# A change to a kernel

A Trainium2 kernel in raw Bass. Each change is traced through the code before it is run; then its result is given, and at the end why.

## The inputs

The reference program's inputs, by name, type and shape:

~~~text
x: float32 [256, 512]
src: int32 [4096]
dst: int32 [4096]
edge_weight: float32 [4096]
L0_gnn_W: float32 [512, 512]
L0_gnn_b: float32 [512]
L0_gnn_diffusion_weights: float32 [4]
L0_ffn_gw1: float32 [512, 256]
L0_ffn_gb1: float32 [256]
L0_ffn_gw2: float32 [256, 8]
L0_ffn_gb2: float32 [8]
L0_ffn_we1: float32 [8, 512, 1024]
L0_ffn_be1: float32 [8, 1024]
L0_ffn_we2: float32 [8, 1024, 512]
L0_ffn_be2: float32 [8, 512]
L1_gnn_weight: float32 [512, 512]
L1_gnn_bias: float32 [512]
L1_ffn_Wr: float32 [8, 512]
L1_ffn_W1: float32 [8, 64, 512]
L1_ffn_W2: float32 [8, 512, 64]
L2_gnn_alpha: float32 [1]
L2_gnn_beta: float32 [1]
L2_gnn_sigma: float32 [1]
L2_ffn_Wg: float32 [512, 16]
L2_ffn_bg: float32 [16]
L2_ffn_We: float32 [16, 512, 512]
L2_ffn_be: float32 [16, 512]
L3_gnn_W: float32 [512, 1024]
L3_gnn_b: float32 [512]
L3_ffn_Wr: float32 [512, 8]
L3_ffn_br: float32 [8]
L3_ffn_W1: float32 [8, 512, 64]
L3_ffn_b1: float32 [8, 64]
L3_ffn_W2: float32 [8, 64, 512]
L3_ffn_b2: float32 [8, 512]
~~~

## The kernel

This version passes the check below. Parts that the changes do not touch are left out, as marked.

~~~python
from contextlib import ExitStack
import concourse.bass as bass
from concourse import mybir
ALU = mybir.AluOpType
ACT = mybir.ActivationFunctionType
F32 = mybir.dt.float32
F32R = mybir.dt.float32r
BF16 = mybir.dt.bfloat16
I32 = mybir.dt.int32
U32 = mybir.dt.uint32
AX_X = mybir.AxisListType.X
P = 128
N = 256
NT = N // P
D = 512
DC = D // P
EDGES = 4096
EC = EDGES // P
EU = 4
HU = 8
EXPERTS = 8
H0 = 1024
HC = H0 // P
LN_EPS = 1e-5
NORM_FLOOR = 1e-12
DIFFUSION_STEPS = 3
SMOOTH_STEPS = 10
GATES2 = 16
def build(nc, x, src, dst, edge_weight, L0_gnn_W, L0_gnn_b, L0_gnn_diffusion_weights, L0_ffn_gw1, L0_ffn_gb1,
# ... lines 30 to 33 left out
    with ExitStack() as ctx:
        def sb(name, shape, dt=F32):
            return ctx.enter_context(nc.sbuf_tensor(name, shape, dt))
        sems = {}
        def sig(name):
            if name not in sems:
                sems[name] = ctx.enter_context(nc.semaphore(name))
            return sems[name]
# ... lines 42 to 44 left out
        GIVEN = {
# ... lines 46 to 55 left out
        def at(stage, name, n):
            given = GIVEN[name]
            return sig(name), n + sum(k for s, k in given.items() if every.index(s) < every.index(stage))
        X = sb("X", [P, NT, D])
# ... lines 60 to 65 left out
        other = halves[:, 1]
        cur = sb("cur", [P, NT, D])
        acc = sb("acc", [P, NT, D])
# ... lines 69 to 89 left out
        spread = sb("spread", [EXPERTS, D])
        edge_i = sb("edge_i", [P, 2, EC], I32)
        edge_f = sb("edge_f", [P, 2, EC])
        ew = sb("ew", [P, EC])
        ew_hi = sb("ew_hi", [P, EC], F32R)
        ew_lo = sb("ew_lo", [P, EC])
        hot_sr = sb("hot_sr", [P, EU, N], F32R)
        hot_dw = sb("hot_dw", [P, EU, 2 * N], F32R)
        cnt = sb("cnt", [P, NT, N])
        adj = sb("adj", [P, NT, N])
        adj_sum = sb("adj_sum", [P, NT])
        adj_inv = sb("adj_inv", [P, NT])
        adj_last = sb("adj_last", [P, NT])
        wgt = sb("wgt", [P, NT, N])
        wgtT = sb("wgtT", [P, NT, N])
        mean_w = sb("mean_w", [P, NT, N])
        deg_inv = sb("deg_inv", [P, N])
        diff_w = sb("diff_w", [P, DIFFUSION_STEPS + 1])
        bias_rows = sb("bias_rows", [70, P])
        bias_cols = sb("bias_cols", [P, 70])
        gb2_b = sb("gb2_b", [P, EXPERTS])
        br_b = sb("br_b", [P, EXPERTS])
        bg_b = sb("bg_b", [P, GATES2])
        be2_sb = sb("be2_sb", [EXPERTS, D])
        b2_sb = sb("b2_sb", [EXPERTS, D])
        b0_b = sb("b0_b", [P, D])
# ... lines 116 to 138 left out
        cw = sb("cw", [P, NT, EXPERTS])
        cwT = sb("cwT", [EXPERTS, N])
        chosen = sb("chosen", [P, NT, EXPERTS], BF16)
        slot = sb("slot", [P, NT, EXPERTS])
        before = sb("before", [P, 4, 4 + EXPERTS])
        plan = sb("plan", [P, 2, EXPERTS], I32)
        off_diag = sb("off_diag", [P, NT, N])
        norm_diag = sb("norm_diag", [P, NT, P])
        cross = supT[:, 0:2, :]
        sim = supT[:, 2:4, :]
        sup = sb("sup", [P, NT, N])
        loopT = sb("loopT", [P, NT, N])
        loop = sb("loop", [P, NT, N])
        loopTs = sb("loopTs", [P, NT, N])
        twoT = sb("twoT", [P, NT, N])
        sc = sb("sc", [P, 16])
        norm = sb("norm", [P, NT])
        r2 = sb("r2", [P, NT])
        rb = sb("rb", [P, NT])
        meanT = sb("meanT", [P, DC])
        pick = sb("pick", [P, 8], U32)
        w0 = sb("w0", [P, DC, D])
# ... lines 161 to 170 left out
        hot_s, hot_d = hots[:, 0], hots[:, 1]
# ... lines 172 to 176 left out
        PS = ctx.enter_context(nc.psum_tensor("PS", [P, 8, 512], F32))
        TR, OUT, SMALL, HID0, HID = 0, 2, 4, 4, 6
        YB, GB = 6, 7
        block = ctx.enter_context(nc.Block())
        @block.sync
        def _(sp):
            def load(to, of, name):
                sp.dma_start(to, of).then_inc(sig(name), 16)
            def load_expert(e, u):
                load(we1_ring[u], L0_ffn_we1[bass.ds(e, 1)].rearrange("a (c p) n -> p (a c) n", p=P), f"ld_we1_slot{u}")
                load(we2_ring[u], L0_ffn_we2[bass.ds(e, 1)].rearrange("a (k p) n -> p (a k) n", p=P), f"ld_we2_slot{u}")
            load(X[:], x.rearrange("(t p) d -> p t d", p=P), "ld_x")
            load(edge_i[:, 0, :], src.rearrange("(p j) -> p j", p=P), "ld_edges")
            load(edge_i[:, 1, :], dst.rearrange("(p j) -> p j", p=P), "ld_edges")
            load(w0[:], L0_gnn_W.rearrange("(c p) n -> p c n", p=P), "ld_w0")
            load(b0_b[:], L0_gnn_b.partition_broadcast(P), "ld_b0")
            load(diff_w[:], L0_gnn_diffusion_weights.partition_broadcast(P), "ld_b0")
            load(bias_rows[0:64, :], L0_ffn_be1.rearrange("e (k p) -> (e k) p", p=P), "ld_bias_rows")
            load(bias_rows[64:66, :], L0_ffn_gb1.rearrange("(k p) -> k p", p=P), "ld_bias_rows")
            load(bias_rows[66:70, :], L3_ffn_b1.rearrange("(a e) f -> a (e f)", a=4), "ld_bias_rows")
            load(gw1[:], L0_ffn_gw1.rearrange("(c p) n -> p c n", p=P), "ld_gate0")
            load(gw2[:], L0_ffn_gw2.rearrange("(c p) n -> p c n", p=P), "ld_gate0")
            load(gb2_b[:], L0_ffn_gb2.partition_broadcast(P), "ld_gate0")
            load(be2_sb[:], L0_ffn_be2, "ld_be2")
            load(ew[:], edge_weight.rearrange("(p j) -> p j", p=P), "ld_ew")
            load_expert(0, 0)
# ... lines 203 to 216 left out
            for c in range(DC):
                load(w2_raw[:, c, :].rearrange("p (e f) -> p e f", e=EXPERTS),
                     L1_ffn_W2[:, c * P:(c + 1) * P, :].rearrange("e p f -> p e f"), "ld_w2_raw")
            sp.wait_ge(sig("counted"), 1)
            load_expert(1, 1)
            with sp.Fori(1, EXPERTS // 2) as g:
# ... lines 223 to 246 left out
        def _(pool):
            g = nc.gpsimd
            g.iota(iota[:], [[1, N]], base=0, channel_multiplier=0,
                   allow_small_or_imprecise_dtypes=True).then_inc(sig("const_iota"), 1)
            g.memset(ident[:], 0.0).then_inc(sig("pool_fill"), 1)
            g.memset(ones[:], 1.0).then_inc(sig("pool_fill"), 1)
# ... lines 253 to 256 left out
            def inverse_std(s):
                for t in range(NT):
                    pool.wait_ge(*at(s, "var", t + 1))
                    g.tensor_scalar(rstd[:, t:t + 1], mv[:, t, 1:2], LN_EPS, None, ALU.add).then_inc(sig("var_eps"), 1)
                    pool.wait_ge(sig("var_eps"), NT * every.index(s) + t + 1)
                    g.tensor_tensor(rstd[:, t:t + 1], rstd[:, t:t + 1], neg_half[:, t:t + 1],
                                    ALU.pow).then_inc(sig("rstd"), 1)
            inverse_std("G0")
            g.iota(iota8[:], [[1, EXPERTS]], base=0, channel_multiplier=0,
                   allow_small_or_imprecise_dtypes=True).then_inc(sig("const_iota"), 1)
            g.memset(ones_b[:], 1.0).then_inc(sig("const_upto"), 1)
            g.memset(before[:], 0.0).then_inc(sig("const_upto"), 1)
            pool.wait_ge(sig("const_upto"), 1)
            g.affine_select(out=upto[:], in_=ones_b[:], compare_op=ALU.is_ge, fill=0.0, base=0,
# ... lines 271 to 280 left out
            for t in range(NT):
                g.affine_select(out=off_diag[:, t, :], in_=off_diag[:, t, :], compare_op=ALU.not_equal, fill=0.0,
                                base=t * P, pattern=[[-1, N]], channel_multiplier=1).then_inc(sig("const_mask"), 1)
            for s in ("F0", "G1", "F1", "G2"):
                inverse_std(s)
            pool.wait_ge(sig("G2_sumsq"), NT)
# ... lines 287 to 292 left out
        def _(dve):
            v = nc.vector
            own = [0]
            def done(ins):
                own[0] += 1
                ins.then_inc(sig("dve_own"), 1)
                dve.wait_ge(sig("dve_own"), own[0])
            def norm_tile(s, t):
                done(v.bn_stats(bn[:, t, :], X[:, t, :]))
                v.bn_aggr(mv[:, t, :], bn[:, t, :]).then_inc(sig("var"), 1)
                dve.wait_ge(*at(s, "rstd", t + 1))
                v.tensor_scalar(xn[:, t, :], X[:, t, :], mv[:, t, 0:1], rstd[:, t:t + 1],
                                ALU.subtract, ALU.mult).then_inc(sig("xn"), 1)
            def top2(s, t, bias, softmax_of_two):
                dve.wait_ge(*at(s, "logits", t + 1))
                of = PS[:, SMALL + t, 0:EXPERTS]
                if bias is None:
                    done(v.tensor_copy(lg[:, t, 0:EXPERTS], of))
                else:
                    done(v.tensor_tensor(lg[:, t, 0:EXPERTS], of, bias[:], ALU.add))
                done(v.max(mx[:, t, :], lg[:, t, 0:EXPERTS]))
                v.tensor_scalar(neg_m[:, t:t + 1], mx[:, t, 0:1], -1.0, None, ALU.mult).then_inc(sig("neg_m"), 1)
                dve.wait_ge(*at(s, "exp", t + 1))
                done(v.reciprocal(rs[:, t:t + 1], sm[:, t:t + 1]))
                done(v.tensor_scalar(sw[:, t, :], ex[:, t, 0:EXPERTS], rs[:, t:t + 1], None, ALU.mult))
                done(v.max(m2[:, t, :], sw[:, t, :]))
                if softmax_of_two:
                    v.tensor_tensor(gap[:, t:t + 1], m2[:, t, 1:2], m2[:, t, 0:1],
                                    ALU.subtract).then_inc(sig("F0_gap"), 1)
                done(v.max_index(ix[:, t, :], m2[:, t, :], sw[:, t, :]))
                done(v.tensor_copy(ixf[:, t, :], ix[:, t, 0:2]))
                if softmax_of_two:
                    done(v.tensor_scalar(chosen[:, t, :], iota8[:], ixf[:, t, 0:1], None, ALU.is_equal))
                    v.scalar_tensor_tensor(chosen[:, t, :], in0=iota8[:], scalar=ixf[:, t, 1:2], in1=chosen[:, t, :],
                                           op0=ALU.is_equal, op1=ALU.add).then_inc(sig("F0_chosen"), 1)
                    dve.wait_ge(sig("F0_gap_exp"), t + 1)
                    done(v.tensor_scalar(pw[:, t, 0:1], gap[:, t:t + 1], 1.0, None, ALU.add))
                    done(v.reciprocal(pw[:, t, 0:1], pw[:, t, 0:1]))
                    done(v.tensor_tensor(pw[:, t, 1:2], pw[:, t, 0:1], gap[:, t:t + 1], ALU.mult))
                    weight = pw
                else:
                    weight = m2
                v.tensor_scalar(cwa[:, t, :], iota8[:], ixf[:, t, 0:1], weight[:, t, 0:1], ALU.is_equal, ALU.mult)
                done(v.tensor_scalar(cwb[:, t, :], iota8[:], ixf[:, t, 1:2], weight[:, t, 1:2],
                                     ALU.is_equal, ALU.mult))
                v.tensor_tensor(cw[:, t, :], cwa[:, t, :], cwb[:, t, :], ALU.add).then_inc(sig("cw"), 1)
            def take_cwT(s, t):
                dve.wait_ge(*at(s, "cwT_ps", t + 1))
                v.tensor_copy(cwT[:, t * P:(t + 1) * P], PS[0:EXPERTS, SMALL + t, 0:P]).then_inc(sig("cwT"), 1)
            def take_support(s):
                dve.wait_ge(*at(s, "supT_ps", 1))
                v.tensor_copy(supT[:, 0:2, :], PS[:, TR, :]).then_inc(sig("supT0"), 1)
            dve.wait_ge(sig("ld_x"), 16)
            for t in range(NT):
                norm_tile("G0", t)
            dve.wait_ge(sig("ld_edges"), 32)
            dve.wait_ge(sig("const_iota"), 1)
            done(v.tensor_copy(edge_f[:], edge_i[:]))
            ends8 = edge_f[:].rearrange("p s (g u) -> p s g u", u=HU)
            hot_s8 = hot_s.rearrange("p (g u) n -> p g u n", u=HU)
            hot_d8 = hot_d.rearrange("p (g u) n -> p g u n", u=HU)
            with dve.Fori(0, EC // HU) as i:
                for u in range(HU):
                    v.tensor_scalar(hot_s8[:, bass.ds(i, 1), u], iota[:], ends8[:, 0, bass.ds(i, 1), u], None,
                                    ALU.is_equal)
                    v.tensor_scalar(hot_d8[:, bass.ds(i, 1), u], iota[:], ends8[:, 1, bass.ds(i, 1), u], None,
                                    ALU.is_equal).then_inc(sig("hot"), 1)
            dve.wait_ge(sig("ld_b0"), 32)
            for t in range(NT):
                dve.wait_ge(sig("G0_h"), t + 1)
                v.tensor_tensor(cur[:, t, :], PS[:, OUT + t, :], b0_b[:], ALU.add).then_inc(sig("G0_cur"), 1)
            dve.wait_ge(sig("counted"), 1)
            for t in range(NT):
                v.tensor_copy(cnt[:, t, :], PS[:, 4 + t, 0:N]).then_inc(sig("cnt"), 1)
            dve.wait_ge(sig("cntT"), 1)
            for t in range(NT):
                ins = v.tensor_tensor(adj[:, t, :], cnt[:, t, :], PS[:, 6 + t, 0:N], ALU.add)
            done(ins)
            for t in range(NT):
                ins = v.tensor_scalar(adj[:, t, :], adj[:, t, :], 1.0, 0.0, ALU.min, ALU.add,
                                      accum_out=adj_sum[:, t:t + 1])
            done(ins)
            for t in range(NT):
                v.tensor_tensor(adj[:, t, t * P:(t + 1) * P], adj[:, t, t * P:(t + 1) * P], ident[:],
                                ALU.add).then_inc(sig("adj"), 1)
            done(v.tensor_scalar(adj_inv[:], adj_sum[:], 1.0, 1.0, ALU.add, ALU.max))
            done(v.reciprocal(adj_inv[:], adj_inv[:]))
            v.tensor_scalar(adj_last[:], adj_inv[:], diff_w[:, DIFFUSION_STEPS:DIFFUSION_STEPS + 1], None, ALU.mult)
            for t in range(NT):
                ins = v.tensor_scalar(acc[:, t, :], cur[:, t, :], diff_w[:, 0:1], None, ALU.mult)
            done(ins)
            for k in range(1, DIFFUSION_STEPS):
                z = (cur, other)[k % 2]
                for t in range(NT):
                    dve.wait_ge(sig("G0_step"), NT * (k - 1) + t + 1)
                    v.tensor_scalar(z[:, t, :], PS[:, (TR, OUT)[k % 2] + t, :], adj_inv[:, t:t + 1], None,
                                    ALU.mult).then_inc(sig("G0_cur"), 1)
                dve.wait_ge(sig("G0_cur"), NT * (k + 1))
                for t in range(NT):
                    ins = v.scalar_tensor_tensor(acc[:, t, :], in0=z[:, t, :], scalar=diff_w[:, k:k + 1],
                                                 in1=acc[:, t, :], op0=ALU.mult, op1=ALU.add)
                done(ins)
            for t in range(NT):
                dve.wait_ge(sig("G0_step"), NT * (DIFFUSION_STEPS - 1) + t + 1)
                done(v.scalar_tensor_tensor(acc[:, t, :], in0=PS[:, (TR, OUT)[DIFFUSION_STEPS % 2] + t, :],
                                            scalar=adj_last[:, t:t + 1], in1=acc[:, t, :], op0=ALU.mult, op1=ALU.add))
                done(v.scalar_tensor_tensor(X[:, t, :], in0=acc[:, t, :], scalar=0.0, in1=X[:, t, :],
                                            op0=ALU.max, op1=ALU.add))
                norm_tile("F0", t)
            dve.wait_ge(sig("bias_ps"), 1)
            v.tensor_copy(bias_cols[:], PS[:, 7, 256:326]).then_inc(sig("bias_cols"), 1)
            dve.wait_ge(sig("ld_gate0"), 48)
            dve.wait_ge(sig("const_iota"), 2)
            for t in range(NT):
                top2("F0", t, gb2_b, True)
            dve.wait_ge(sig("F0_place"), 1)
            place = PS[:, GB, 0:NT * EXPERTS].rearrange("p (t e) -> p t e", t=NT)
            done(v.tensor_tensor(slot[:], place, chosen[:], ALU.mult))
            done(v.tensor_scalar(slot[:], slot[:], -1.0, None, ALU.add))
            def pick_tokens(e):
                for t in range(NT):
                    ins = v.tensor_scalar(pickT[:, t, :], iota[:, 0:P], slot[:, t, bass.ds(e, 1)], None, ALU.is_equal)
                ins.then_inc(sig("F0_pickT"), 1)
            pick_tokens(0)
            done(v.tensor_scalar(before[:, 0, 4:4 + EXPERTS], PS[:, GB, 2 * EXPERTS:3 * EXPERTS], float(P), None,
                                 ALU.is_gt))
            v.tensor_copy(plan[:, 0, :], before[:, 0, 4:4 + EXPERTS])
            done(v.tensor_tensor(before[:, 1, 4:4 + EXPERTS], before[:, 0, 3:3 + EXPERTS],
                                 before[:, 0, 2:2 + EXPERTS], ALU.add))
            for k in range(1, 3):
                done(v.tensor_tensor(before[:, k + 1, 4:4 + EXPERTS], before[:, k, 4:4 + EXPERTS],
                                     before[:, k, 4 - 2 ** k:4 - 2 ** k + EXPERTS], ALU.add))
            v.tensor_copy(plan[:, 1, :], before[:, 3, 4:4 + EXPERTS]).then_inc(sig("F0_plan"), 1)
            dve.wait_ge(sig("ld_ew"), 16)
            done(v.tensor_copy(ew_hi[:], ew[:]))
# ... lines 428 to 431 left out
            def weighted(g):
                for u in range(EU):
                    v.tensor_scalar(hot_sr[:, u, :], iota[:], ends[:, 0, bass.ds(g, 1), u], None, ALU.is_equal)
                    v.tensor_scalar(hot_dw[:, u, 0:N], iota[:], ends[:, 1, bass.ds(g, 1), u],
                                    hi[:, bass.ds(g, 1), u], ALU.is_equal, ALU.mult)
                    v.tensor_scalar(hot_dw[:, u, N:2 * N], iota[:], ends[:, 1, bass.ds(g, 1), u],
                                    lo[:, bass.ds(g, 1), u], ALU.is_equal, ALU.mult).then_inc(sig("hotw"), 1)
            for t in range(NT):
                take_cwT("F0", t)
            for t in range(NT):
                dve.wait_ge(*at("F0", "out", t + 1))
                ins = v.tensor_tensor(X[:, t, :], PS[:, OUT + t, :], X[:, t, :], ALU.add)
            ins.then_inc(sig("F0_added"), 1)
            weighted(0)
            dve.wait_ge(sig("F0_plan"), 1)
            def add_block(e):
                for t in range(NT):
                    ins = v.scalar_tensor_tensor(X[:, t, :], in0=PS[:, OUT + t, :], scalar=cw[:, t, bass.ds(e, 1)],
                                                 in1=X[:, t, :], op0=ALU.mult, op1=ALU.add)
                return ins
            def add_expert(e):
                dve.wait_ge(sig("F0_scattered"), e + 1)
                dve.wait_ge(sig("F0_added"), e + 1)
                add_block(e).then_inc(sig("F0_added"), 1)
            def expert(e, first=False, last=False):
                second = dve.value_load(plan[0:1, 0, bass.ds(e, 1)], min_val=0, max_val=1)
                s = dve.value_load(plan[0:1, 1, bass.ds(e, 1)], min_val=0, max_val=EXPERTS)
                if not last:
                    dve.wait_ge(sig("F0_gath_ps"), e * 2 + 2)
                    pick_tokens(e + 1)
                if not first:
                    add_expert(e - 1)
                dve.wait_ge(sig("F0_y"), e + 1)
                dve.wait_ge(sig("F0_y_hi"), e + 1)
                v.tensor_tensor(y_lo[:], PS[:, YB, :], y_hi[:].bitcast(F32), ALU.subtract).then_inc(sig("F0_y_lo"), 1)
                with dve.If(second > 0):
                    for t in range(NT):
                        ins = v.tensor_scalar(pickT2[:, t, :], iota[:, P:2 * P], slot[:, t, bass.ds(e, 1)], None,
                                              ALU.is_equal)
                    ins.then_inc(sig("second_dve"), 1)
                    dve.wait_ge(sig("second_pe"), s * 5 + 5)
                    dve.wait_ge(sig("F0_added"), e + 1)
                    add_block(e).then_inc(sig("second_dve"), 1)
                    dve.wait_ge(sig("second_dve"), s * 2 + 2)
                    v.memset(touched, 0.0)
                if not last:
                    dve.wait_ge(sig("hotw_used"), e * EU + EU)
                    weighted(e + 1)
# ... lines 480 to 482 left out
            expert(EXPERTS - 1, last=True)
            dve.wait_ge(sig("hotw_used"), EC)
            for t in range(NT):
                ins = v.tensor_copy(wgt[:, t, :], PS[:, TR + t, 0:N])
            done(ins)
            for t in range(NT):
                v.tensor_tensor(wgt[:, t, :], PS[:, TR + t, N:2 * N], wgt[:, t, :], ALU.add).then_inc(sig("wgt"), 1)
            add_expert(EXPERTS - 1)
            dve.wait_ge(sig("F0_added"), EXPERTS + 1)
            for t in range(NT):
                norm_tile("G1", t)
# ... lines 494 to 511 left out
            def small_experts(s, bias):
                top2(s, 0, bias, False)
                take_cwT(s, 0)
                top2(s, 1, bias, False)
                for t in range(NT):
                    if t:
                        take_cwT(s, t)
                    dve.wait_ge(*at(s, "spread", t + 1))
                    dve.wait_ge(*at(s, "act", t + 1))
                    hidden = wide[:, t * DC:(t + 1) * DC, 0:P]
                    v.tensor_tensor(hidden, hidden, PS[:, TR + t, :].rearrange("p (k n) -> p k n", k=DC),
                                    ALU.mult).then_inc(sig("hid"), 1)
# ... lines 524 to 562 left out
            for t in range(NT):
                v.tensor_scalar(acc[:, t, :], xn[:, t, :], rb[:, t:t + 1], None, ALU.mult).then_inc(sig("G2_const"), 1)
            dve.wait_ge(sig("G2_loopT"), NT)
            for t in range(NT):
# ... lines 567 to 569 left out
            for t in range(NT):
                dve.wait_ge(sig("G2_const_ps"), t + 1)
                v.scalar_tensor_tensor(spare[:, t, :], in0=PS[:, OUT + t, :], scalar=r2[:, t:t + 1],
                                       in1=acc[:, t, :], op0=ALU.mult, op1=ALU.add).then_inc(sig("G2_const2"), 1)
            for t in range(NT):
                dve.wait_ge(sig("G2_twoT_ps"), t + 1)
                v.tensor_copy(twoT[:, t, :], PS[:, 4 + t, 0:N]).then_inc(sig("G2_twoT"), 1)
            dve.wait_ge(sig("G2_const2"), NT)
            for t in range(NT):
# ... lines 579 to 624 left out
            for t in range(NT):
                dve.wait_ge(*at("F3", "out", t + 1))
                v.tensor_tensor(X[:, t, :], PS[:, OUT + t, :], X[:, t, :], ALU.add).then_inc(sig("X_final"), 1)
        @block.scalar
        def _(act):
            a = nc.scalar
            def take_transposed(s, t):
                act.wait_ge(*at(s, "xT", t + 1))
                of = PS[:, TR:TR + 2, :].rearrange("p b (c n) -> p (b c) n", c=2)[:, :, t * P:(t + 1) * P]
                a.activation(xnT[:, :, t * P:(t + 1) * P], of, ACT.Copy).then_inc(sig("xnT"), 1)
            def router_exp(s, t, softmax_of_two=False):
                act.wait_ge(*at(s, "neg_m", t + 1))
                a.activation(ex[:, t, 0:EXPERTS], lg[:, t, 0:EXPERTS], ACT.Exp, bias=neg_m[:, t:t + 1],
                             accum_out=sm[:, t:t + 1]).then_inc(sig("exp"), 1)
                if softmax_of_two:
                    act.wait_ge(sig("F0_gap"), t + 1)
                    a.activation(gap[:, t:t + 1], gap[:, t:t + 1], ACT.Exp).then_inc(sig("F0_gap_exp"), 1)
            def take_support(s):
                act.wait_ge(*at(s, "supT_ps", 2))
                a.activation(supT[:, 2:4, :], PS[:, TR + 1, :], ACT.Copy).then_inc(sig("supT1"), 1)
            def activate(s, t, func, bias):
                act.wait_ge(*at(s, "hidden", t + 1))
                if bias:
                    for k in range(DC):
                        ins = a.activation(wide[:, t * DC + k, 0:P], PS[:, HID + t, k * P:(k + 1) * P], func,
                                           bias=bias_cols[:, 66 + k:67 + k])
                else:
                    ins = a.activation(wide[:, t * DC:(t + 1) * DC, 0:P],
                                       PS[:, HID + t, :].rearrange("p (k n) -> p k n", k=DC), func)
                ins.then_inc(sig("act"), 1)
# ... lines 655 to 672 left out
            def take_gathered(e, u):
                act.wait_ge(sig("F0_gath_ps"), e * 2 + 1)
                a.activation(put[:, u, :], PS[:, YB, 0:N], ACT.Copy).then_inc(sig("F0_gath"), 1)
                act.wait_ge(sig("F0_gath_ps"), e * 2 + 2)
                a.activation(gathT, gb, ACT.Copy).then_inc(sig("F0_gath"), 1)
            def expert(g, u, last=False):
                e = g * 2 + u
                second = act.value_load(plans[0:1, 0, bass.ds(g, 1), u], min_val=0, max_val=1)
                s = act.value_load(plans[0:1, 1, bass.ds(g, 1), u], min_val=0, max_val=EXPERTS)
                def gelu(k, bias, name):
                    a.activation(hid0[:, k, :], PS[:, HID0 + k // 4, (k % 4) * P:(k % 4 + 1) * P], ACT.Gelu,
                                 bias=bias).then_inc(sig(name), 1)
# ... lines 685 to 692 left out
                with act.If(second > 0):
                    a.activation(be1_now[:], be1_cols[:, bass.ds(g, 1), u, :], ACT.Copy).then_inc(sig("second_act"), 1)
                    act.wait_ge(sig("second_pe"), s * 5 + 1)
                    a.activation(put2, PS[:, HID0, 0:N], ACT.Copy)
# ... lines 697 to 729 left out
            def take_w3T(k):
                act.wait_ge(sig("w3T_ps"), k + 1)
                a.activation(w3T[:, k, :], PS[:, 4 + k % 4, :], ACT.Copy).then_inc(sig("w3T"), 1)
# ... lines 733 to 751 left out
        def _(pe):
            mm = nc.tensor.matmul
            turn = nc.tensor.transpose
            def transposes(s, t):
                pe.wait_ge(*at(s, "xn", t + 1))
                if t:
                    pe.wait_ge(*at(s, "xnT", t))
                for c in range(DC):
                    ins = turn(PS[:, TR + c // 2, (c % 2) * N + t * P:(c % 2) * N + (t + 1) * P],
                               xn[:, t, c * P:(c + 1) * P], ident[:])
                ins.then_inc(sig("xT"), 1)
            def xnT_ready(s, t):
                pe.wait_ge(*at(s, "xnT", t + 1))
            def project(t, lhsT, w, name="out", more=False, first=True):
                for c in range(DC):
                    ins = mm(PS[:, OUT + t, :], lhsT(c, t), w[:, c, :], start=first and c == 0,
                             stop=not more and c == DC - 1)
                if not more:
                    ins.then_inc(sig(name), 1)
            def of_xnT(c, t):
                return xnT[:, c, t * P:(t + 1) * P]
            def of_supT(c, t):
                return supT[:, c, t * P:(t + 1) * P]
            def of_wide(c, t):
                return wide[:, t * DC + c, 0:P]
            def logits(t, lhsT, w, chunks):
                for c in range(chunks):
                    ins = mm(PS[:, SMALL + t, 0:EXPERTS], lhsT(c, t), w[:, c, :], start=c == 0, stop=c == chunks - 1)
                ins.then_inc(sig("logits"), 1)
            def transpose_cw(s, t):
                pe.wait_ge(*at(s, "cw", t + 1))
                turn(PS[0:EXPERTS, SMALL + t, 0:P], cw[:, t, :], ident[:]).then_inc(sig("cwT_ps"), 1)
            def aggregate(m):
                for c in range(DC):
                    for t in range(NT):
                        ins = mm(PS[:, TR + c // 2, (c % 2) * N:(c % 2 + 1) * N], xn[:, t, c * P:(c + 1) * P], m[:, t, :],
                                 start=t == 0, stop=t == NT - 1)
                    if c % 2 == 1:
                        ins.then_inc(sig("supT_ps"), 1)
            def graph_step(lhsT, z, bank, name, ready):
                for t in range(NT):
                    for k in range(NT):
                        if t == 0:
                            ready(k)
                        ins = mm(PS[:, bank + t, :], lhsT[:, k, t * P:(t + 1) * P], z[:, k, :],
                                 start=k == 0, stop=k == NT - 1)
                    ins.then_inc(sig(name), 1)
            pe.wait_ge(sig("const_ident"), 1)
            for t in range(NT):
                transposes("G0", t)
                xnT_ready("G0", t)
                pe.wait_ge(sig("ld_w0"), 16)
                project(t, of_xnT, w0, "G0_h")
            hot_s8 = hot_s.rearrange("p (g u) n -> p g u n", u=HU)
            hot_d8 = hot_d.rearrange("p (g u) n -> p g u n", u=HU)
            def count_edges(g, n, u, first, last):
                pe.wait_ge(sig("hot"), n)
                for t in range(NT):
                    ins = mm(PS[:, 4 + t, 0:N], hot_s8[:, g, u, t * P:(t + 1) * P],
                             hot_d8[:, g, u, :], start=first, stop=last)
                return ins
            for u in range(HU):
                count_edges(0, u + 1, u, u == 0, False)
            with pe.Fori(1, EC // HU - 1) as i:
                for u in range(HU):
                    pe.wait_ge(sig("hot"), i * HU + (u + 1))
                    for t in range(NT):
                        mm(PS[:, 4 + t, 0:N],
                           hot_s8[:, bass.ds(i, 1), u, t * P:(t + 1) * P].rearrange("p a n -> p (a n)"),
                           hot_d8[:, bass.ds(i, 1), u].rearrange("p a n -> p (a n)"), start=False, stop=False)
            for u in range(HU):
                ins = count_edges(EC // HU - 1, EC - HU + u + 1, u, False, u == HU - 1)
            ins.then_inc(sig("counted"), 1)
            pe.wait_ge(sig("cnt"), NT)
            for t in range(NT):
                for k in range(NT):
                    ins = turn(PS[:, 6 + t, k * P:(k + 1) * P], cnt[:, k, t * P:(t + 1) * P], ident[:])
            ins.then_inc(sig("cntT"), 1)
            pe.wait_ge(sig("adj"), NT)
            for k in range(DIFFUSION_STEPS):
                graph_step(adj, (cur, other)[k % 2], (OUT, TR)[k % 2], "G0_step",
                           lambda j: pe.wait_ge(sig("G0_cur"), NT * k + j + 1))
            pe.wait_ge(sig("ld_w1_raw"), 16)
            for c in range(DC):
                if c >= 2:
                    pe.wait_ge(sig("w1T"), c - 1)
                for k in range(DC):
                    ins = turn(PS[:, 6 + c % 2, k * P:(k + 1) * P], w1_raw[:, k, c * P:(c + 1) * P], ident[:])
# ... lines 840 to 844 left out
            for t in range(NT):
                transposes("F0", t)
                xnT_ready("F0", t)
                for j in range(NT):
                    for c in range(DC):
# ... lines 850 to 852 left out
                pe.wait_ge(sig("F0_gate_act"), NT * (t + 1))
                logits(t, lambda c, t: wide[:, c, t * P:(t + 1) * P], gw2, NT)
            pe.wait_ge(sig("const_upto"), 3)
            pe.wait_ge(sig("F0_chosen"), 1)
            mm(PS[:, GB, 0:EXPERTS], upto[:], chosen[:, 0, :], start=True, stop=True)
            pe.wait_ge(sig("F0_chosen"), 2)
            for k in range(2):
                cols = PS[:, GB, (k + 1) * EXPERTS:(k + 2) * EXPERTS]
                mm(cols, ones_b[:], chosen[:, 0, :], start=True, stop=False)
                ins = mm(cols, (upto, ones_b)[k][:], chosen[:, 1, :], start=False, stop=True)
            ins.then_inc(sig("F0_place"), 1)
            for t in range(NT):
                transpose_cw("F0", t)
            pe.wait_ge(sig("ld_be2"), 16)
            for t in range(NT):
                pe.wait_ge(*at("F0", "cwT", t + 1))
                mm(PS[:, OUT + t, :], cwT[:, t * P:(t + 1) * P], be2_sb[:], start=True, stop=True).then_inc(sig("out"), 1)
            plans = plan[:].rearrange("p a (g u) -> p a g u", u=2)
            def gather(picks):
                for c in range(DC):
                    for t in range(NT):
                        ins = mm(PS[:, GB, c * P:(c + 1) * P], xn[:, t, c * P:(c + 1) * P], picks[:, t, :],
                                 start=t == 0, stop=t == NT - 1)
                return ins
            def turn_picks(bank, picks):
                for t in range(NT):
                    ins = turn(PS[:, bank, t * P:(t + 1) * P], picks[:, t, :], ident[:])
                return ins
            def gather_expert(e):
                pe.wait_ge(sig("F0_pickT"), e + 1)
                turn_picks(YB, pickT).then_inc(sig("F0_gath_ps"), 1)
                gather(pickT).then_inc(sig("F0_gath_ps"), 1)
            def hidden_units(u, tokens, name):
                for k in range(HC):
                    for c in range(DC):
                        ins = mm(PS[:, HID0 + k // 4, (k % 4) * P:(k % 4 + 1) * P],
                                 we1_ring[u][:, c, k * P:(k + 1) * P], tokens[:, c, :], start=c == 0, stop=c == DC - 1)
                    if k % 4 == 3:
                        ins.then_inc(sig(name), 1)
            def scatter(e, u):
                pe.wait_ge(sig("F0_y_hi"), e + 1)
                pe.wait_ge(sig("F0_y_lo"), e + 1)
                pe.wait_ge(sig("F0_added"), e + 1)
                for t in range(NT):
                    for part, of in enumerate((y_hi, y_lo)):
                        ins = mm(PS[:, OUT + t, :], put[:, u, t * P:(t + 1) * P], of[:], start=part == 0, stop=part == 1)
                ins.then_inc(sig("F0_scattered"), 1)
            def expert(g, u, first=False, last=False):
                e = g * 2 + u
                second = pe.value_load(plans[0:1, 0, bass.ds(g, 1), u], min_val=0, max_val=1)
                s = pe.value_load(plans[0:1, 1, bass.ds(g, 1), u], min_val=0, max_val=EXPERTS)
                pe.wait_ge(sig(f"ld_we1_slot{u}"), g * 16 + 16)
                pe.wait_ge(sig("F0_gath"), e * 2 + 2)
                hidden_units(u, gathT, "F0_hidden")
                if not first:
                    pe.wait_ge(sig("hotw"), e * EU + 1)
                    scatter(e - 1, (u + 1) % 2)
                if not last:
                    gather_expert(e + 1)
                    pe.wait_ge(sig("F0_gath"), e * 2 + 3)
                pe.wait_ge(sig(f"ld_we2_slot{u}"), g * 16 + 16)
                for k in range(HC):
                    pe.wait_ge(sig("F0_act"), e * HC + (k + 1))
                    ins = mm(PS[:, YB, :], hid0[:, k, :], we2_ring[u][:, k, :], start=k == 0, stop=k == HC - 1)
                ins.then_inc(sig("F0_y"), 1)
                with pe.If(second > 0):
                    pe.wait_ge(sig("second_dve"), s * 2 + 1)
                    if not last:
                        pe.wait_ge(sig("F0_gath"), e * 2 + 4)
                    turn_picks(HID0, pickT2)
# ... lines 923 to 931 left out
                    pe.wait_ge(sig("second_act"), s * (HC + 3) + (HC + 3))
                    pe.wait_ge(sig("F0_added"), e + 1)
                    for t in range(NT):
                        ins = mm(PS[:, OUT + t, :], put2[:, t * P:(t + 1) * P], y2, start=True, stop=True)
# ... lines 936 to 980 left out
            def small_experts(s, wr, w1, w2, b2):
                def hidden(t):
                    for k in range(DC):
                        for c in range(DC):
                            ins = mm(PS[:, HID + t, k * P:(k + 1) * P], w1[:, c, k * P:(k + 1) * P], of_xnT(c, t),
                                     start=c == 0, stop=c == DC - 1)
                    ins.then_inc(sig("hidden"), 1)
                def spread_weights(t):
                    pe.wait_ge(*at(s, "cwT", t + 1))
                    for k in range(DC):
                        ins = mm(PS[:, TR + t, k * P:(k + 1) * P], spread[:, k * P:(k + 1) * P],
                                 cwT[:, t * P:(t + 1) * P], start=True, stop=True)
                    ins.then_inc(sig("spread"), 1)
# ... lines 994 to 1024 left out
            def transpose_w3(k):
                for c in range(DC):
                    ins = turn(PS[:, 4 + k % 4, c * P:(c + 1) * P], w3_raw[:, c, k * P:(k + 1) * P], ident[:])
                ins.then_inc(sig("w3T_ps"), 1)
# ... lines 1029 to 1032 left out
            pe.wait_ge(sig("G2_loopT"), NT)
            graph_step(loopT, acc, OUT, "G2_const_ps", lambda k: pe.wait_ge(sig("G2_const"), k + 1))
            pe.wait_ge(sig("G2_loop"), NT)
            pe.wait_ge(sig("G2_loopTs"), NT)
# ... lines 1037 to 1043 left out
            for k in range(SMOOTH_STEPS // 2):
                graph_step(twoT, (other, cur)[k % 2] if k else xn, (OUT, TR)[k % 2], "G2_two",
                           lambda j: pe.wait_ge(sig("G2_cur"), NT * (k - 1) + j + 1) if k else None)
            transposes("F2", 0)
            pe.wait_ge(*at("F2", "xn", NT))
# ... lines 1049 to 1088 left out
_INS = ['x', 'src', 'dst', 'edge_weight', 'L0_gnn_W', 'L0_gnn_b', 'L0_gnn_diffusion_weights', 'L0_ffn_gw1',
# ... lines 1090 to 1093 left out
def kernel(**inputs):
# ... lines 1095 to 1100 left out
    for name in _INS:
        a = _np.ascontiguousarray(inputs[name])
        arrays[f"in_{name}_dram"] = a
        args.append(nc.dram_tensor(f"in_{name}_dram", a.shape, _mybir.dt.from_np(a.dtype), kind="ExternalInput").ap())
    args.append(nc.dram_tensor("out_dram", (N, D), F32, kind="ExternalOutput").ap())
# ... lines 1106 to 1109 left out
~~~

## The check

Each version is built for the chip and then run in the instruction-level simulator with its race detector on. The run must end, and the outputs must be finite and agree with the reference within bounds. A version can fail by a data race, a semaphore race, a deadlock, NaN or inf, wrong values, a read of memory that it has not written, or a refusal by the build. The simulator fills memory that was never written with NaN and refuses most reads of bytes that still belong to an earlier tile.

## Change 1, to the kernel above

~~~diff
--- before.py
+++ after.py
@@ -99,7 +99,6 @@
         adj = sb("adj", [P, NT, N])
         adj_sum = sb("adj_sum", [P, NT])
         adj_inv = sb("adj_inv", [P, NT])
-        adj_last = sb("adj_last", [P, NT])
         wgt = sb("wgt", [P, NT, N])
         wgtT = sb("wgtT", [P, NT, N])
         mean_w = sb("mean_w", [P, NT, N])
@@ -151,6 +150,7 @@
         loop = sb("loop", [P, NT, N])
         loopTs = sb("loopTs", [P, NT, N])
         twoT = sb("twoT", [P, NT, N])
+        scaled, scaled2, poly = loop, loopT, twoT
         sc = sb("sc", [P, 16])
         norm = sb("norm", [P, NT])
         r2 = sb("r2", [P, NT])
@@ -185,9 +185,9 @@
             def load_expert(e, u):
                 load(we1_ring[u], L0_ffn_we1[bass.ds(e, 1)].rearrange("a (c p) n -> p (a c) n", p=P), f"ld_we1_slot{u}")
                 load(we2_ring[u], L0_ffn_we2[bass.ds(e, 1)].rearrange("a (k p) n -> p (a k) n", p=P), f"ld_we2_slot{u}")
-            load(X[:], x.rearrange("(t p) d -> p t d", p=P), "ld_x")
             load(edge_i[:, 0, :], src.rearrange("(p j) -> p j", p=P), "ld_edges")
             load(edge_i[:, 1, :], dst.rearrange("(p j) -> p j", p=P), "ld_edges")
+            load(X[:], x.rearrange("(t p) d -> p t d", p=P), "ld_x")
             load(w0[:], L0_gnn_W.rearrange("(c p) n -> p c n", p=P), "ld_w0")
             load(b0_b[:], L0_gnn_b.partition_broadcast(P), "ld_b0")
             load(diff_w[:], L0_gnn_diffusion_weights.partition_broadcast(P), "ld_b0")
@@ -297,12 +297,16 @@
                 own[0] += 1
                 ins.then_inc(sig("dve_own"), 1)
                 dve.wait_ge(sig("dve_own"), own[0])
-            def norm_tile(s, t):
+            def row_stats(t):
                 done(v.bn_stats(bn[:, t, :], X[:, t, :]))
                 v.bn_aggr(mv[:, t, :], bn[:, t, :]).then_inc(sig("var"), 1)
+            def normalise(s, t):
                 dve.wait_ge(*at(s, "rstd", t + 1))
                 v.tensor_scalar(xn[:, t, :], X[:, t, :], mv[:, t, 0:1], rstd[:, t:t + 1],
                                 ALU.subtract, ALU.mult).then_inc(sig("xn"), 1)
+            def norm_tile(s, t):
+                row_stats(t)
+                normalise(s, t)
             def top2(s, t, bias, softmax_of_two):
                 dve.wait_ge(*at(s, "logits", t + 1))
                 of = PS[:, SMALL + t, 0:EXPERTS]
@@ -342,21 +346,26 @@
             def take_support(s):
                 dve.wait_ge(*at(s, "supT_ps", 1))
                 v.tensor_copy(supT[:, 0:2, :], PS[:, TR, :]).then_inc(sig("supT0"), 1)
-            dve.wait_ge(sig("ld_x"), 16)
-            for t in range(NT):
-                norm_tile("G0", t)
             dve.wait_ge(sig("ld_edges"), 32)
             dve.wait_ge(sig("const_iota"), 1)
             done(v.tensor_copy(edge_f[:], edge_i[:]))
             ends8 = edge_f[:].rearrange("p s (g u) -> p s g u", u=HU)
             hot_s8 = hot_s.rearrange("p (g u) n -> p g u n", u=HU)
             hot_d8 = hot_d.rearrange("p (g u) n -> p g u n", u=HU)
-            with dve.Fori(0, EC // HU) as i:
+            def one_hots(i):
                 for u in range(HU):
                     v.tensor_scalar(hot_s8[:, bass.ds(i, 1), u], iota[:], ends8[:, 0, bass.ds(i, 1), u], None,
                                     ALU.is_equal)
                     v.tensor_scalar(hot_d8[:, bass.ds(i, 1), u], iota[:], ends8[:, 1, bass.ds(i, 1), u], None,
                                     ALU.is_equal).then_inc(sig("hot"), 1)
+            one_hots(0)
+            dve.wait_ge(sig("ld_x"), 16)
+            for t in range(NT):
+                row_stats(t)
+            for t in range(NT):
+                normalise("G0", t)
+            with dve.Fori(1, EC // HU) as i:
+                one_hots(i)
             dve.wait_ge(sig("ld_b0"), 32)
             for t in range(NT):
                 dve.wait_ge(sig("G0_h"), t + 1)
@@ -377,25 +386,30 @@
                                 ALU.add).then_inc(sig("adj"), 1)
             done(v.tensor_scalar(adj_inv[:], adj_sum[:], 1.0, 1.0, ALU.add, ALU.max))
             done(v.reciprocal(adj_inv[:], adj_inv[:]))
-            v.tensor_scalar(adj_last[:], adj_inv[:], diff_w[:, DIFFUSION_STEPS:DIFFUSION_STEPS + 1], None, ALU.mult)
-            for t in range(NT):
-                ins = v.tensor_scalar(acc[:, t, :], cur[:, t, :], diff_w[:, 0:1], None, ALU.mult)
+            for t in range(NT):
+                v.tensor_scalar(scaled[:, t, :], adj[:, t, :], adj_inv[:, t:t + 1], None, ALU.mult).then_inc(sig("G0_scaled"), 1)
+            for t in range(NT):
+                v.tensor_scalar(acc[:, t, :], cur[:, t, :], diff_w[:, 0:1], None, ALU.mult)
+                ins = v.tensor_scalar(poly[:, t, :], adj[:, t, :], diff_w[:, 1:2], None, ALU.mult)
             done(ins)
-            for k in range(1, DIFFUSION_STEPS):
-                z = (cur, other)[k % 2]
-                for t in range(NT):
-                    dve.wait_ge(sig("G0_step"), NT * (k - 1) + t + 1)
-                    v.tensor_scalar(z[:, t, :], PS[:, (TR, OUT)[k % 2] + t, :], adj_inv[:, t:t + 1], None,
-                                    ALU.mult).then_inc(sig("G0_cur"), 1)
-                dve.wait_ge(sig("G0_cur"), NT * (k + 1))
-                for t in range(NT):
-                    ins = v.scalar_tensor_tensor(acc[:, t, :], in0=z[:, t, :], scalar=diff_w[:, k:k + 1],
-                                                 in1=acc[:, t, :], op0=ALU.mult, op1=ALU.add)
-                done(ins)
-            for t in range(NT):
-                dve.wait_ge(sig("G0_step"), NT * (DIFFUSION_STEPS - 1) + t + 1)
-                done(v.scalar_tensor_tensor(acc[:, t, :], in0=PS[:, (TR, OUT)[DIFFUSION_STEPS % 2] + t, :],
-                                            scalar=adj_last[:, t:t + 1], in1=acc[:, t, :], op0=ALU.mult, op1=ALU.add))
+            for k in range(2, DIFFUSION_STEPS + 1):
+                for t in range(NT):
+                    dve.wait_ge(sig("G0_power"), NT * (k - 2) + t + 1)
+                    power = PS[:, (TR, HID)[k % 2] + t, 0:N]
+                    if k < DIFFUSION_STEPS:
+                        v.tensor_scalar((scaled, scaled2)[(k - 1) % 2][:, t, :], power, adj_inv[:, t:t + 1], None,
+                                        ALU.mult).then_inc(sig("G0_scaled"), 1)
+                for t in range(NT):
+                    ins = v.scalar_tensor_tensor(poly[:, t, :], in0=PS[:, (TR, HID)[k % 2] + t, 0:N],
+                                                 scalar=diff_w[:, k:k + 1], in1=poly[:, t, :], op0=ALU.mult, op1=ALU.add)
+                    if k == DIFFUSION_STEPS:
+                        ins.then_inc(sig("G0_poly"), 1)
+                if k < DIFFUSION_STEPS:
+                    done(ins)
+            for t in range(NT):
+                dve.wait_ge(sig("G0_step"), t + 1)
+                done(v.scalar_tensor_tensor(acc[:, t, :], in0=PS[:, OUT + t, :], scalar=adj_inv[:, t:t + 1],
+                                            in1=acc[:, t, :], op0=ALU.mult, op1=ALU.add))
                 done(v.scalar_tensor_tensor(X[:, t, :], in0=acc[:, t, :], scalar=0.0, in1=X[:, t, :],
                                             op0=ALU.max, op1=ALU.add))
                 norm_tile("F0", t)
@@ -408,14 +422,15 @@
             dve.wait_ge(sig("F0_place"), 1)
             place = PS[:, GB, 0:NT * EXPERTS].rearrange("p (t e) -> p t e", t=NT)
             done(v.tensor_tensor(slot[:], place, chosen[:], ALU.mult))
+            v.tensor_scalar(before[:, 0, 4:4 + EXPERTS], PS[:, GB, 2 * EXPERTS:3 * EXPERTS], float(P), None, ALU.is_gt)
             done(v.tensor_scalar(slot[:], slot[:], -1.0, None, ALU.add))
             def pick_tokens(e):
                 for t in range(NT):
                     ins = v.tensor_scalar(pickT[:, t, :], iota[:, 0:P], slot[:, t, bass.ds(e, 1)], None, ALU.is_equal)
                 ins.then_inc(sig("F0_pickT"), 1)
             pick_tokens(0)
-            done(v.tensor_scalar(before[:, 0, 4:4 + EXPERTS], PS[:, GB, 2 * EXPERTS:3 * EXPERTS], float(P), None,
-                                 ALU.is_gt))
+            for t in range(NT):
+                take_cwT("F0", t)
             v.tensor_copy(plan[:, 0, :], before[:, 0, 4:4 + EXPERTS])
             done(v.tensor_tensor(before[:, 1, 4:4 + EXPERTS], before[:, 0, 3:3 + EXPERTS],
                                  before[:, 0, 2:2 + EXPERTS], ALU.add))
@@ -436,12 +451,6 @@
                                     hi[:, bass.ds(g, 1), u], ALU.is_equal, ALU.mult)
                     v.tensor_scalar(hot_dw[:, u, N:2 * N], iota[:], ends[:, 1, bass.ds(g, 1), u],
                                     lo[:, bass.ds(g, 1), u], ALU.is_equal, ALU.mult).then_inc(sig("hotw"), 1)
-            for t in range(NT):
-                take_cwT("F0", t)
-            for t in range(NT):
-                dve.wait_ge(*at("F0", "out", t + 1))
-                ins = v.tensor_tensor(X[:, t, :], PS[:, OUT + t, :], X[:, t, :], ALU.add)
-            ins.then_inc(sig("F0_added"), 1)
             weighted(0)
             dve.wait_ge(sig("F0_plan"), 1)
             def add_block(e):
@@ -461,6 +470,11 @@
                     pick_tokens(e + 1)
                 if not first:
                     add_expert(e - 1)
+                else:
+                    for t in range(NT):
+                        dve.wait_ge(*at("F0", "out", t + 1))
+                        ins = v.tensor_tensor(X[:, t, :], PS[:, OUT + t, :], X[:, t, :], ALU.add)
+                    ins.then_inc(sig("F0_added"), 1)
                 dve.wait_ge(sig("F0_y"), e + 1)
                 dve.wait_ge(sig("F0_y_hi"), e + 1)
                 v.tensor_tensor(y_lo[:], PS[:, YB, :], y_hi[:].bitcast(F32), ALU.subtract).then_inc(sig("F0_y_lo"), 1)
@@ -797,40 +811,47 @@
                                  start=k == 0, stop=k == NT - 1)
                     ins.then_inc(sig(name), 1)
             pe.wait_ge(sig("const_ident"), 1)
-            for t in range(NT):
-                transposes("G0", t)
+            hot_s8 = hot_s.rearrange("p (g u) n -> p g u n", u=HU)
+            hot_d8 = hot_d.rearrange("p (g u) n -> p g u n", u=HU)
+            def count_edges(g, first=False, last=False):
+                for u in range(HU):
+                    pe.wait_ge(sig("hot"), g * HU + (u + 1))
+                    for t in range(NT):
+                        ins = mm(PS[:, 4 + t, 0:N],
+                                 hot_s8[:, bass.ds(g, 1), u, t * P:(t + 1) * P].rearrange("p a n -> p (a n)"),
+                                 hot_d8[:, bass.ds(g, 1), u].rearrange("p a n -> p (a n)"),
+                                 start=first and u == 0, stop=last and u == HU - 1)
+                return ins
+            def project_h(t):
                 xnT_ready("G0", t)
                 pe.wait_ge(sig("ld_w0"), 16)
                 project(t, of_xnT, w0, "G0_h")
-            hot_s8 = hot_s.rearrange("p (g u) n -> p g u n", u=HU)
-            hot_d8 = hot_d.rearrange("p (g u) n -> p g u n", u=HU)
-            def count_edges(g, n, u, first, last):
-                pe.wait_ge(sig("hot"), n)
-                for t in range(NT):
-                    ins = mm(PS[:, 4 + t, 0:N], hot_s8[:, g, u, t * P:(t + 1) * P],
-                             hot_d8[:, g, u, :], start=first, stop=last)
-                return ins
-            for u in range(HU):
-                count_edges(0, u + 1, u, u == 0, False)
+            count_edges(0, first=True)
+            for t in range(NT):
+                transposes("G0", t)
+            project_h(0)
             with pe.Fori(1, EC // HU - 1) as i:
-                for u in range(HU):
-                    pe.wait_ge(sig("hot"), i * HU + (u + 1))
-                    for t in range(NT):
-                        mm(PS[:, 4 + t, 0:N],
-                           hot_s8[:, bass.ds(i, 1), u, t * P:(t + 1) * P].rearrange("p a n -> p (a n)"),
-                           hot_d8[:, bass.ds(i, 1), u].rearrange("p a n -> p (a n)"), start=False, stop=False)
-            for u in range(HU):
-                ins = count_edges(EC // HU - 1, EC - HU + u + 1, u, False, u == HU - 1)
-            ins.then_inc(sig("counted"), 1)
+                count_edges(i)
+            project_h(1)
+            count_edges(EC // HU - 1, last=True).then_inc(sig("counted"), 1)
             pe.wait_ge(sig("cnt"), NT)
             for t in range(NT):
                 for k in range(NT):
                     ins = turn(PS[:, 6 + t, k * P:(k + 1) * P], cnt[:, k, t * P:(t + 1) * P], ident[:])
             ins.then_inc(sig("cntT"), 1)
             pe.wait_ge(sig("adj"), NT)
-            for k in range(DIFFUSION_STEPS):
-                graph_step(adj, (cur, other)[k % 2], (OUT, TR)[k % 2], "G0_step",
-                           lambda j: pe.wait_ge(sig("G0_cur"), NT * k + j + 1))
+            for k in range(2, DIFFUSION_STEPS + 1):
+                of = (scaled, scaled2)[k % 2]
+                for t in range(NT):
+                    for j in range(NT):
+                        if t == 0:
+                            pe.wait_ge(sig("G0_scaled"), NT * (k - 2) + j + 1)
+                        ins = mm(PS[:, (TR, HID)[k % 2] + t, 0:N], adj[:, j, t * P:(t + 1) * P], of[:, j, :],
+                                 start=j == 0, stop=j == NT - 1)
+                    ins.then_inc(sig("G0_power"), 1)
+            pe.wait_ge(sig("G0_cur"), NT)
+            pe.wait_ge(sig("G0_poly"), NT)
+            graph_step(poly, cur, OUT, "G0_step", lambda j: None)
             pe.wait_ge(sig("ld_w1_raw"), 16)
             for c in range(DC):
                 if c >= 2:
@@ -863,10 +884,6 @@
             ins.then_inc(sig("F0_place"), 1)
             for t in range(NT):
                 transpose_cw("F0", t)
-            pe.wait_ge(sig("ld_be2"), 16)
-            for t in range(NT):
-                pe.wait_ge(*at("F0", "cwT", t + 1))
-                mm(PS[:, OUT + t, :], cwT[:, t * P:(t + 1) * P], be2_sb[:], start=True, stop=True).then_inc(sig("out"), 1)
             plans = plan[:].rearrange("p a (g u) -> p a g u", u=2)
             def gather(picks):
                 for c in range(DC):
@@ -903,10 +920,17 @@
                 s = pe.value_load(plans[0:1, 1, bass.ds(g, 1), u], min_val=0, max_val=EXPERTS)
                 pe.wait_ge(sig(f"ld_we1_slot{u}"), g * 16 + 16)
                 pe.wait_ge(sig("F0_gath"), e * 2 + 2)
+                if first:
+                    pe.wait_ge(*at("F0", "cwT", NT))
                 hidden_units(u, gathT, "F0_hidden")
                 if not first:
                     pe.wait_ge(sig("hotw"), e * EU + 1)
                     scatter(e - 1, (u + 1) % 2)
+                else:
+                    pe.wait_ge(sig("ld_be2"), 16)
+                    for t in range(NT):
+                        mm(PS[:, OUT + t, :], cwT[:, t * P:(t + 1) * P], be2_sb[:], start=True,
+                           stop=True).then_inc(sig("out"), 1)
                 if not last:
                     gather_expert(e + 1)
                     pe.wait_ge(sig("F0_gath"), e * 2 + 3)
~~~

### Trace

1. Hunks in diff order.
- `adj_last` is dropped. `scaled, scaled2, poly = loop, loopT, twoT` is added (aliases, [P, 2, 256]).
- SP: the edge loads go before the load of X.
- DVE: `norm_tile` is split into `row_stats` and `normalise`. Group 0 of the one-hots precedes G0's norms, and `Fori(1, 4)` makes the rest.
- DVE diffusion: a matrix polynomial replaces three vector steps. Semaphores `G0_scaled`, `G0_power`, `G0_poly`; banks TR (0,1), HID (6,7), OUT (2,3).
- DVE F0: the `is_gt` into `before` moves ahead of `pick_tokens(0)`, `take_cwT` ahead of `plan`, and the X add into `expert`'s first branch.
- PE: `count_edges` is regrouped around the G0 transposes and projections. Powers are formed, then one `graph_step`. The `be2` products move into the first `expert`.

2. Start-up: can it deadlock? PE waits `const_ident`, then `hot` for 1..8. DVE's `one_hots(0)` needs `ld_edges` 32 and `const_iota` 1. The latter comes from Pool's first instruction, before Pool's `inverse_std("G0")` waits on `var`. DVE then gives `var` 1 and 2, Pool answers with `rstd` 1 and 2, and DVE gives `xn` 1 and 2. No engine waits on a later one.

3. Edge counting by numbers: EC = 32 and HU = 8, so there are 4 groups. DVE makes group 0, then 1..3; `hot` ends at 32. PE takes group 0 (1..8), `Fori(1, 3)` takes 1 and 2 (9..24), and the last call takes 3 (25..32). Only `first and u == 0` starts, once per bank 4 and 5. In between, PE writes bank 0/1 (transposes) and bank 2/3 (`project_h`). The Trainium skill's PSUM page limits the clearing of a starting matmul to the bank that it writes, so the open sums in 4 and 5 keep their bits. `bass.ds(0, 1)` gives the same [P, 1, N] view as the loop does.

4. Does splitting the norms leave an unordered read? `normalise` t = 0 reads `mv[:, 0]` after `rstd` ≥ 1, which Pool raises only after `var` ≥ 1. For t = 1 the value is 2 in both. `bn` and `mv` have a column per t. `rstd` column 1 may be written while column 0 is read; the bytes differ. Closed.

5. Transposes of both tiles now precede `project_h(0)`. `transposes("G0", 1)` still waits `xnT` ≥ 1, so ACT's read of banks 0/1 for t = 0 is over. ACT then writes `xnT` columns 128..255 while PE may read columns 0..127. `project_h(1)` waits `xnT` ≥ 2, so both ACT reads of TR are finished before any later PE write there.

6. `G0_h` reaches 2 only after PE's loop over groups 1 and 2. DVE waits on it after finishing its whole `Fori`, so all `hot` increments exist by then. DVE reads banks 2/3 while PE may finish group 3 in 4/5: separate banks.

7. Algebra. Formerly z_k = D⁻¹A z_{k-1}. Now `scaled` = D⁻¹A; power 2 = A·`scaled`; `scaled2` = D⁻¹·power 2; power 3 = A·`scaled2`. `of = (scaled, scaled2)[k % 2]` gives `scaled` at k = 2 and `scaled2` at k = 3; DVE writes `(scaled, scaled2)[(k - 1) % 2]`, which is `scaled2` at k = 2. `poly` = w1·A + w2·AD⁻¹A + w3·AD⁻¹AD⁻¹A. `adj` is count plus transposed count, clipped, plus identity, hence symmetric; each term is symmetric, so using `poly` as lhsT is right. The last step multiplies by `adj_inv` and adds w0·`cur`. The weights match the old sum.

8. Semaphores there. DVE gives `G0_scaled` 1, 2; PE's k = 2 waits for 1, 2 and gives `G0_power` 1, 2. DVE waits for 1, 2 and gives `G0_scaled` 3, 4; PE's k = 3 waits for 3, 4 (2·1 + j + 1) and gives `G0_power` 3, 4, which DVE awaits. `G0_poly` 1, 2 follow, then PE's `G0_step` 1, 2 and DVE's waits for 1, 2. No cycle.

9. Banks there. k = 2 uses 0/1, k = 3 uses 6/7. Banks 6/7 held cntT, and DVE's read precedes `adj`, which PE waits on (≥ 2). DVE reads bank 0 while PE writes bank 1: different. The later w1 transposes into 6/7 come after `pe.wait_ge(sig("G0_poly"), NT)`, which covers DVE's last read. OUT was read for `cur`, covered by `G0_cur` ≥ 2.

10. Same-engine hazards on DVE. The VectorE page says that its drain does not protect a read after a write. `scaled` reads `adj` and `adj_inv` after the two `done` calls. `poly` is written, `done`, updated at k = 2, `done`, updated at k = 3. `acc` is written before `done(ins)`. All covered.

11. Who owns `loop`, `loopT`, `twoT`? The printed lines use them only in G2, far later behind F0 and G1. Views in the left-out lines 161 to 176 cannot be checked. Nor can left-out waits on `G0_step` or `G0_cur`, whose totals fall from 6 to 2; no printed line waits for the old totals.

12. F0: does losing the `cwT` wait before `gather_expert(0)` expose bank 7? `gather` overwrites GB, where `is_gt` reads columns 16..23. Formerly the `cwT` wait, issued after `plan`, protected it. Now `is_gt` is issued before `done(v.tensor_scalar(slot...))` and before the `F0_pickT` increment, on which PE waits. Closed by the move. `before[:, 0]` is likewise complete before `plan` reads it.

13. Banks 4/5 serve both SMALL and HID0. `take_cwT` reads them; `hidden_units` now starts after `pe.wait_ge(*at("F0", "cwT", NT))`. Closed. `take_cwT` waits for `cwT_ps`, which PE raises before waiting for `F0_pickT`: no cycle.

14. First expert. PE: hidden units, `be2` products (`out` 1, 2), `gather_expert(1)` waiting `F0_pickT` 2. DVE: waits `F0_gath_ps` 2, gives `F0_pickT` 2, waits `out`, adds into X, gives `F0_added` 1, then waits `F0_y`. PE's first `scatter`, and the second block's write into OUT, wait for `F0_added` ≥ e + 1, so bank 2/3 is read first.

15. `pe.value_load(plans...)` needs `plan` complete. The removed `cwT` wait implied that; an explicit `F0_plan` wait on PE would be in the left-out 936 to 980. DVE prints such a wait even for its own engine, but PE's own is not visible.

16. Forecast: no fault follows from the printed lines. The riskiest new access is PE's write of HID0 over SMALL, closed by the `cwT` wait in `expert`. What remains is left-out lines on aliases, old semaphore totals and `plan`. A pass is expected.

Verdict before the run: it passes the check (chance of passing: 82 in 100).

### Result

The version passed the check.

## Why change 1 passed

A near version failed with a data race:

~~~text
PsumBankConflict: PSUM bank conflict (core 0): PE WRITE(PS) and the earlier DVE READ(PS) both use PSUM bank 4, partitions 0-31, and nothing orders them: the earlier instruction is DVE instruction #153 and engine PE is only synchronized with DVE instructions through #150.
Prior Instruction I-655 : DVE TensorCopy wait:S[cwT_ps]>=1 out=[dt.float32@cwT_set:[[256, 8], [1, 128]]] in=[dt.float32@PS_set+2048:[[4096, 8], [1, 128]]]  update:S[cwT]++1
[cut]
~~~

From that version to this one:

~~~diff
--- before.py
+++ after.py
@@ -430,4 +430,6 @@
                 ins.then_inc(sig("F0_pickT"), 1)
             pick_tokens(0)
+            for t in range(NT):
+                take_cwT("F0", t)
             v.tensor_copy(plan[:, 0, :], before[:, 0, 4:4 + EXPERTS])
             done(v.tensor_tensor(before[:, 1, 4:4 + EXPERTS], before[:, 0, 3:3 + EXPERTS],
@@ -450,6 +452,4 @@
                     v.tensor_scalar(hot_dw[:, u, N:2 * N], iota[:], ends[:, 1, bass.ds(g, 1), u],
                                     lo[:, bass.ds(g, 1), u], ALU.is_equal, ALU.mult).then_inc(sig("hotw"), 1)
-            for t in range(NT):
-                take_cwT("F0", t)
             weighted(0)
             dve.wait_ge(sig("F0_plan"), 1)
@@ -921,4 +921,6 @@
                 pe.wait_ge(sig(f"ld_we1_slot{u}"), g * 16 + 16)
                 pe.wait_ge(sig("F0_gath"), e * 2 + 2)
+                if first:
+                    pe.wait_ge(*at("F0", "cwT", NT))
                 hidden_units(u, gathT, "F0_hidden")
                 if not first:
@@ -928,5 +930,4 @@
                     pe.wait_ge(sig("ld_be2"), 16)
                     for t in range(NT):
-                        pe.wait_ge(*at("F0", "cwT", t + 1))
                         mm(PS[:, OUT + t, :], cwT[:, t * P:(t + 1) * P], be2_sb[:], start=True,
                            stop=True).then_inc(sig("out"), 1)
~~~

The easiest place to break is PSUM banks 4 and 5, which in F0 serve both `SMALL` and `HID0`: both are 4. `take_cwT("F0", t)` reads bank 4 + t on DVE, and `hidden_units` writes both banks on PE. The passing kernel put `pe.wait_ge(*at("F0", "cwT", t + 1))` before the `be2_sb` products, and so before any expert. Change 1 moves those products behind `hidden_units`, so that wait no longer comes first. In its place, `pe.wait_ge(*at("F0", "cwT", NT))` stands ahead of `hidden_units` in the first expert.

The near version waited on `cwT` only at the products, after the writes. The message names I-655, the DVE copy with `wait:S[cwT_ps]>=1` at `PS_set+2048`, which is 2048 / 512 = bank 4, so tile 0. PE was synchronized only through DVE #150, and this copy is #153. The PE write is not named; it is likely `hidden_units`.

The rule comes from the message, and the Trainium skill's PSUM page agrees: TensorE and VectorE must not touch one bank and quadrant at once. Moving `take_cwT` ahead of `plan` also places it before the `F0_plan` increment, and the new wait does not then hold PE behind the `ew` work. No run of the early `take_cwT` without the new wait is shown.

On a chip. No chip run of this version is shown, and a pass in the simulator leaves that open.

The trace in hindsight. Step 13 decided it: it named the SMALL/HID0 overlap in banks 4/5 and the wait ahead of `hidden_units`. Steps 11 and 15 rested on left-out lines. For the simulator, the pass settles both doubts: the aliases, the `G0_step` and `G0_cur` totals falling from 6 to 2, and PE's reads of `plan`. The near message bears on step 15. At least six DVE instructions stand there between the `F0_pickT` increment and #153, so #150 lies after that increment; PE likely waits on `F0_plan`.

To carry over. When matmuls move later on PE, check whether the wait in front of them also guarded a PSUM bank for the instructions now issued ahead of them. Match banks through every constant that names them, as with `SMALL` and `HID0`.
